# Rework of the expert-choice selection, the one-hot index build, the first row gather and the tail waits in the MoE half of a fused attention and FFN kernel

A Trainium2 kernel in raw Bass, reviewed for correctness before it was run.

## The reference

~~~python
import numpy as np
import jax
import jax.numpy as jnp
def _softmax(x, axis=-1):
    return jax.nn.softmax(x, axis=axis)
def _gelu(x):
    return jax.nn.gelu(x, approximate=True)
def _silu(x):
    return jax.nn.silu(x)
def _sigmoid(x):
    return jax.nn.sigmoid(x)
def _layernorm(x, axis=-1, eps=1e-05):
    m = jnp.mean(x, axis=axis, keepdims=True)
    v = jnp.var(x, axis=axis, keepdims=True)
    return (x - m) / jnp.sqrt(v + eps)
def _scatter_add(tgt, idx, src, axis=0):
    return tgt.at[idx].add(src)
def _segment_sum(src, seg, n):
    return jax.ops.segment_sum(src, seg, n)
kernel_name = 'mk_seq_postln_d1_jaxref_r4_0fdc2e'
def setup_inputs(seed: int=0):
    np.random.seed(seed)
    _w = jnp.asarray
    def _L0_attn_setup():
        import jax, jax.numpy as jnp
        import numpy as np
        LN_EPS = 1e-05
        def _phi(x):
            return jax.nn.elu(x) + 1.0
        key = jax.random.key(seed)
        ks = jax.random.split(key, 5)
        B, N, D = (4, 2048, 256)
        s = 1.0 / np.sqrt(D)
        return {'H': jax.random.normal(ks[0], (B, N, D), dtype=jnp.float32), 'W_qkv': jax.random.normal(ks[1], (3 * D, D), dtype=jnp.float32) * s, 'b_qkv': jax.random.normal(ks[2], (3 * D,), dtype=jnp.float32) * 0.01, 'W_proj': jax.random.normal(ks[3], (D, D), dtype=jnp.float32) * s, 'b_proj': jax.random.normal(ks[4], (D,), dtype=jnp.float32) * 0.01, 'gamma': jnp.ones((D,), dtype=jnp.float32), 'beta': jnp.zeros((D,), dtype=jnp.float32)}
    _L0_attn_in = _L0_attn_setup()
    def _L0_ffn_setup():
        import jax, jax.numpy as jnp
        import numpy as np
        B, S, H = (4, 512, 256)
        E = 8
        GS = 2
        NG = E // GS
        F = int(H * 4 * (2.0 / 3.0))
        key = jax.random.key(seed)
        ks = jax.random.split(key, 7)
        sc_h = 1.0 / np.sqrt(H)
        sc_f = 1.0 / np.sqrt(F)
        return {'x': jax.random.normal(ks[0], (B, S, H), dtype=jnp.float32), 'Wr': jax.random.normal(ks[1], (H, E), dtype=jnp.float32) * sc_h, 'br': jnp.zeros((E,), dtype=jnp.float32), 'W_up': jax.random.normal(ks[2], (NG, H, F), dtype=jnp.float32) * sc_h, 'b_up': jax.random.normal(ks[3], (NG, F), dtype=jnp.float32) * 0.01, 'W_down': jax.random.normal(ks[4], (E, F, H), dtype=jnp.float32) * sc_f, 'b_down': jax.random.normal(ks[5], (E, H), dtype=jnp.float32) * 0.01}
    _L0_ffn_in = _L0_ffn_setup()
    _d = {'L0_attn_H': _L0_attn_in['H'], 'L0_attn_W_qkv': _L0_attn_in['W_qkv'], 'L0_attn_b_qkv': _L0_attn_in['b_qkv'], 'L0_attn_W_proj': _L0_attn_in['W_proj'], 'L0_attn_b_proj': _L0_attn_in['b_proj'], 'L0_attn_gamma': _L0_attn_in['gamma'], 'L0_attn_beta': _L0_attn_in['beta'], 'L0_ffn_Wr': _L0_ffn_in['Wr'], 'L0_ffn_br': _L0_ffn_in['br'], 'L0_ffn_W_up': _L0_ffn_in['W_up'], 'L0_ffn_b_up': _L0_ffn_in['b_up'], 'L0_ffn_W_down': _L0_ffn_in['W_down'], 'L0_ffn_b_down': _L0_ffn_in['b_down']}
    _x0 = _d['L0_attn_H']
    _d['L0_attn_H'] = jax.random.normal(jax.random.fold_in(jax.random.key(seed), 1), (1, 4096, 256), dtype=_x0.dtype)
    del _x0
    return _d
def reference(L0_attn_H, L0_attn_W_qkv, L0_attn_b_qkv, L0_attn_W_proj, L0_attn_b_proj, L0_attn_gamma, L0_attn_beta, L0_ffn_Wr, L0_ffn_br, L0_ffn_W_up, L0_ffn_b_up, L0_ffn_W_down, L0_ffn_b_down):
    def _L0_attn_ref(H, W_qkv, b_qkv, W_proj, b_proj, gamma, beta):
        import jax, jax.numpy as jnp
        import numpy as np
        LN_EPS = 1e-05
        def _phi(x):
            return jax.nn.elu(x) + 1.0
        B, N, D = H.shape
        num_heads = 16
        head_dim = D // num_heads
        residual = H
        qkv = jnp.einsum('bnd,ed->bne', H, W_qkv) + b_qkv
        qkv = qkv.reshape(B, N, 3, num_heads, head_dim).transpose(2, 0, 3, 1, 4)
        q, k, v = (qkv[0], qkv[1], qkv[2])
        q = _phi(q)
        k = _phi(k)
        kv = jnp.einsum('bhnd,bhnv->bhdv', k, v)
        k1 = k.sum(axis=2)
        qkv_out = jnp.einsum('bhnd,bhdv->bhnv', q, kv)
        qk1 = jnp.sum(q * k1[:, :, None, :], axis=-1, keepdims=True)
        out = qkv_out / jnp.clip(qk1, 1e-06, None)
        out = out.reshape(B, N, D)
        out = jnp.einsum('bnd,ed->bne', out, W_proj) + b_proj
        mu = out.mean(axis=-1, keepdims=True)
        var = out.var(axis=-1, keepdims=True)
        out = (out - mu) * jax.lax.rsqrt(var + LN_EPS) * gamma + beta
        return out + residual
    def _L0_ffn_ref(x, Wr, br, W_up, b_up, W_down, b_down):
        import jax, jax.numpy as jnp
        import numpy as np
        B, S, H = (4, 512, 256)
        E = 8
        GS = 2
        NG = E // GS
        F = int(H * 4 * (2.0 / 3.0))
        b, s, h = x.shape
        n_tok = b * s
        k = n_tok // E
        xf = x.reshape(n_tok, h)
        logits = xf @ Wr + br
        Sm = jax.nn.softmax(logits, axis=-1)
        G_t, idx_t = jax.lax.top_k(Sm.T, k)
        G = G_t.T
        idx = idx_t.T
        tokens = xf[idx]
        group = jnp.arange(E) // GS
        Wu = W_up[group]
        bu = b_up[group]
        mid = jax.nn.silu(jnp.einsum('keh,ehf->kef', tokens, Wu) + bu)
        out = jnp.einsum('kef,efh->keh', mid, W_down) + b_down
        y = jnp.zeros_like(xf).at[idx].add(G[..., None] * out)
        return y.reshape(b, s, h)
    x = L0_attn_H
    x = _layernorm(x + _L0_attn_ref(x, L0_attn_W_qkv, L0_attn_b_qkv, L0_attn_W_proj, L0_attn_b_proj, L0_attn_gamma, L0_attn_beta), axis=-1)
    x = _layernorm(x + _L0_ffn_ref(x, L0_ffn_Wr, L0_ffn_br, L0_ffn_W_up, L0_ffn_b_up, L0_ffn_W_down, L0_ffn_b_down), axis=-1)
    return x
_drawn_inputs = setup_inputs
def setup_inputs(seed=0):
    import zlib
    import numpy as np
    out = dict(_drawn_inputs(seed))
    spreads = {'L0_attn_gamma': (1.0, 0.2), 'L0_attn_beta': (0.0, 0.1), 'L0_ffn_br': (0.0, 0.1)}
    factors = {'L0_ffn_b_up': 25.214, 'L0_ffn_b_down': 8.0}
    for name, (base, spread) in spreads.items():
        noise = np.random.default_rng([zlib.crc32(name.encode()), seed]).standard_normal(out[name].shape)
        drawn = base * np.exp(spread * noise) if base else spread * noise
        out[name] = jnp.asarray(drawn.astype(out[name].dtype))
    for name, factor in factors.items():
        out[name] = (out[name] * factor).astype(out[name].dtype)
    return out
~~~

## The kernel before

This version passed the check below.

Parts that the change does not touch are left out, as marked.

~~~python
from contextlib import ExitStack
import numpy as np
import concourse.bass as bass
from concourse import mybir
P = 128
ALU = mybir.AluOpType
ACT = mybir.ActivationFunctionType
AX = mybir.AxisListType
F32 = mybir.dt.float32
BF16 = mybir.dt.bfloat16
I32 = mybir.dt.int32
N = 4096
D = 256
C = D // P
HEADS = 16
HD = D // HEADS
HH = HEADS // C
TB = 4
BLK = TB * P
NT = N // P
NB = NT // TB
E = 8
GS = 2
G = E // GS
F = int(D * 4 * (2.0 / 3.0))
FT = -(-F // P)
FR = F - (FT - 1) * P
KSEL = N // E
KT = KSEL // P
EPS = 1e-5
ROW = D + E
HC = D + 2
CH = 2 * P
NCH = N // CH
BITS = 30
RB = 2
ROUNDS = BITS // RB
LATE = E - GS
NORMS = NT + GS * KT
CAND = (1 << RB) - 1
C_ID, C_HEAD, C_SAME, C_BEFORE, C_IOTA = (P * i for i in range(5))
C_HEAD8 = 5 * P
C_FOUR = C_HEAD8 + HH
C_TILE = C_FOUR + KT
C_PART = C_TILE + NT
C_HALF = C_PART + 1
C_EPS = C_HALF + 2 * TB
C_NEG = C_EPS + 2 * TB
C_PICK = C_NEG + 2 * TB
C_ALL = C_PICK + P
R_BK, R_BP, R_GAMMA, R_BETA = (D * i for i in range(4))
R_BR = 4 * D
R_ALL = R_BR + E
PER = N // 2 // P
PARTS = 3
HALF = PER // TB
def constants():
# ... lines 58 to 73 left out
    return c, np.tile(np.array(steps, np.int32), (P, 1))
def build(nc, x, xt, xtq, wqkv, bq, bv, wp, rows, wr, wup, bup, wdn, cst, steps, out):
    with ExitStack() as ctx:
        def sb(name, shape, dt=F32):
            return ctx.enter_context(nc.sbuf_tensor(name, shape, dt))
        def sem(name):
            return ctx.enter_context(nc.semaphore(name))
        table = nc.dram_tensor("table", [N, ROW], F32, kind="Internal").ap()
        ysum = nc.dram_tensor("ysum", [N, D], F32, kind="Internal").ap()
        ps = ctx.enter_context(nc.psum_tensor("ps", [P, 8, 512], F32))
# ... lines 84 to 124 left out
        pick_parts = sb("pick_parts", [PARTS * 32, P], BF16)
        lg = sb("lg", [P, NT, E])
        mx = sb("mx", [P, NT])
        sm = sb("sm", [P, NT])
        prob = sb("prob", [P, NT, E])
        sv = sb("sv", [P, CH])
        cand = sb("cand", [P, CAND], I32)
        thr = sb("thr", [P, 1 + CAND])
        cnt = sb("cnt", [P, CAND], BF16)
        same = sb("same", [P, P], BF16)
        junk = sb("junk", [P, CAND, CH])
        chosen = sb("chosen", [P, CH])
        place = sb("place", [P, CH])
        above = sb("above", [P, CH])
        equal = sb("equal", [P, CH])
        scan = sb("scan", [P, CH])
        ends = sb("ends", [P, 4])
        need = sb("need", [P, 1])
        slot_i = sb("slot_i", [P, CH], I32)
        part_i = sb("part_i", [P, CH], I32)
        part_f = sb("part_f", [P, CH])
        four_i = sb("four_i", [P, CH], I32)
        four_f = sb("four_f", [P, CH])
        dead = ht_all[:].rearrange("p c n -> p (c n)")
        mid = dead[:, 0:FT * KSEL].rearrange("p (f k) -> p f k", f=FT)
        hot = dead[:, FT * KSEL:FT * KSEL + NT * P // 2].bitcast(BF16).rearrange("p (s k) -> p s k", s=NT)
        spare = sb("spare", [P, 1])
        eq4 = sb("eq4", [P, NT, KT])
        pay = sb("pay", [P, NT, 2, KT], BF16)
        idp = sb("idp", [P, 2 * KT])
        idx = sb("idx", [P, 2, KT], I32)
        idx_add = sb("idx_add", [P, KT], I32)
        gate = sb("gate", [P, 2, KT])
        wup_s = sb("wup_s", [P, C, F])
        wdn_s = sb("wdn_s", [P, FT, D])
        xg = sb("xg", [P, KT, ROW])
        xgt = sb("xgt", [P, C, KSEL])
        yb = sb("yb", [P, KT, D])
        y_late = early[:, 0:KT * D].rearrange("p (j d) -> p j d", j=KT)
        o_late = early[:, KT * D:3 * KT * D].rearrange("p (k j d) -> p k j d", k=GS, j=KT)
        stats = early[:, 3 * KT * D:4 * KT * D]
        fst = stats[:, 0:TB * 6].rearrange("p (t s) -> p t s", t=TB)
        fmv = stats[:, 32:32 + 2 * NORMS].rearrange("p (t s) -> p t s", s=2)
        fve, frs, fmr, fnm = (stats[:, at:at + NORMS] for at in range(32 + 2 * NORMS, 32 + 6 * NORMS, NORMS))
        s_stood = sem("s_stood")
        s_keyw = sem("s_keyw")
        s_rows = sem("s_rows")
        s_wts = sem("s_wts")
        s_ring = [sem(f"s_ring{i}") for i in range(2)]
        s_h = [sem(f"s_h{i}") for i in range(2)]
        s_ht = sem("s_ht")
# ... lines 176 to 222 left out
        s_kept = sem("s_kept")
        s_cand = sem("s_cand")
        s_cnt = sem("s_cnt")
        s_tot = sem("s_tot")
        s_sel = sem("s_sel")
        s_pick = sem("s_pick")
        s_pickmm = sem("s_pickmm")
        s_slot = sem("s_slot")
        s_spare = sem("s_spare")
        s_wup = sem("s_wup")
        s_wdn = sem("s_wdn")
        s_eq4 = sem("s_eq4")
        s_hot = sem("s_hot")
        s_idmm = sem("s_idmm")
        s_idp = sem("s_idp")
        s_idx = sem("s_idx")
        s_gat = sem("s_gat")
        s_gate = sem("s_gate")
        s_xtmm = sem("s_xtmm")
        s_xt = sem("s_xt")
        s_umm = sem("s_umm")
        s_mid = sem("s_mid")
        s_midone = sem("s_midone")
        s_dmm = sem("s_dmm")
        s_y = sem("s_y")
        s_idadd = sem("s_idadd")
        s_ybfree = sem("s_ybfree")
# ... lines 250 to 305 left out
        def _(sp):
            sp.dma_start(wqkv_s[:, :, D:2 * D], wqkv.rearrange("(c p) e -> p c e", p=P)[:, :, D:2 * D]).then_inc(s_keyw, 16)
            def load_block(i, half):
                b = 2 * i + half
                cols = bass.ds(b * BLK, BLK)
                sp.dma_start(ht_ring[:, half], xt_t[:, :, cols]).then_inc(s_ring[half], 16)
                sp.dma_start(h_all[:, bass.ds(b * TB, TB), 0:D], x_t[:, bass.ds(b * TB, TB), :]).then_inc(s_h[half], 16)
            sp.dma_start(ht_ring[:, 0], xt_t[:, :, 0:BLK]).then_inc(s_ring[0], 16)
            sp.dma_start(rw[:], rows).then_inc(s_rows, 16)
# ... lines 315 to 338 left out
            def load_up(g):
                sp.dma_start(wup_s[:], wup[bass.ds(g, 1)].rearrange("g (c p) f -> p (g c) f", p=P)).then_inc(s_wup, 16)
            def load_down(e):
                full = (FT - 1) * P
                sp.dma_start(wdn_s[:, 0:FT - 1, :],
                             wdn[bass.ds(e, 1), 0:full, :].rearrange("g (f p) d -> p (g f) d", p=P)).then_inc(s_wdn, 16)
                sp.dma_start(wdn_s[0:FR + 1, FT - 1:FT, :],
                             wdn[bass.ds(e, 1), full:F + 1, :].rearrange("g p d -> p g d")).then_inc(s_wdn, 16)
            load_up(0)
            load_down(0)
            def store(m, u):
                stand(sp, s_x1, TB * m + (u + 1 + TB))
                tile = TB * m + u
                sp.dma_start(table_t[:, bass.ds(tile, 1), 0:D], x1[:, u:u + 1, :]).then_inc(s_x1out[u], 16)
                sp.dma_start(ysum_t[:, bass.ds(tile, 1), :], x1[:, u:u + 1, :]).then_inc(s_x1out[u], 16)
            def regroup(row, t):
                sp.dma_start(att[:, t % TB:t % TB + 1, :], heads[:, bass.ds(row, 1), :]).then_inc(s_attin[t % TB], 16)
            def move(n, t, kind):
                row = TB * (n - HALF) + t
# ... lines 358 to 378 left out
            with sp.Fori(1, G - 1) as g:
                stand(sp, s_umm, GS * FT * g)
                load_up(g)
                for k in range(GS):
                    stand(sp, s_dmm, GS * KT * g + KT * k)
                    load_down(GS * g + k)
            sp.wait_ge(s_umm, FT * LATE)
            load_up(G - 1)
            sp.wait_ge(s_dmm, KT * LATE)
            load_down(LATE)
            sp.wait_ge(s_ybfree, LATE + 1)
            sp.wait_ge(s_gat, 16 * KT * E)
            sp.wait_ge(s_ylate, 16 * KT)
            for b in range(NB):
                tiles = slice(b * TB, (b + 1) * TB)
                sp.dma_start(h_all[:, tiles, 0:D], ysum_t[:, tiles, :]).then_inc(s_yin[b], 16)
            def store_block(b):
                tiles = slice(b * TB, (b + 1) * TB)
                sp.dma_start(out_t[:, tiles, :], h_all[:, tiles, 0:D]).then_inc(s_out, 16)
            for b in range(2):
                sp.wait_ge(s_fin, TB * (b + 1))
                store_block(b)
            sp.wait_ge(s_dmm, KT * (E - 1))
            load_down(E - 1)
            for b in range(2, NB // 2):
                sp.wait_ge(s_fin, TB * (b + 1))
                store_block(b)
            for b in range(NB // 2, NB - 2):
                sp.wait_ge(s_fin_last, TB * (b - NB // 2 + 1))
                sp.wait_ge(s_ylate, 2 * 16 * KT)
                store_block(b + 2)
                sp.wait_ge(s_fin, TB * (b + 1) + KT)
                store_block(b)
            sp.wait_ge(s_late, 16 * GS * KT)
        @block.tensor
        def _(pe):
            def keys(i, j, kind):
                bank = j % 2
                if has(kind, j, 0):
# ... lines 418 to 523 left out
            pe.wait_ge(s_prob, 1)
            for h in range(2):
                mm = pe.transpose(ps[:, 0, h * P:(h + 1) * P], prob[:, h * NCH:(h + 1) * NCH, :].rearrange("p i e -> p (i e)"), ident)
            mm.then_inc(s_svmm, 1)
            with pe.Fori(0, ROUNDS // 5) as turn:
                for k in range(5):
                    pe.wait_ge(s_cnt, 5 * turn + (k + 1))
                    pe.matmul(ps[:, 1, 0:CAND], same[:], cnt[:], start=True, stop=True).then_inc(s_tot, 1)
            pe.wait_ge(s_sel, 1)
            pe.matmul(ps[:, 1, 0:1], cs[:, C_SAME:C_SAME + P], ends[:, 0:1], start=True, stop=True)
            pe.matmul(ps[:, 1, 1:2], cs[:, C_BEFORE:C_BEFORE + P], scan[:, CH - 1:CH], start=True, stop=True).then_inc(s_tot, 1)
            pe.wait_ge(s_sel, 2)
            pe.matmul(ps[:, 1, 0:1], cs[:, C_BEFORE:C_BEFORE + P], place[:, CH - 1:CH], start=True, stop=True).then_inc(s_tot, 1)
            pe.wait_ge(s_pick, 8)
            for h in range(2):
                mm = pe.transpose(ps[:, 0, h * P:(h + 1) * P], scan[:, h * P:(h + 1) * P], ident)
            mm.then_inc(s_pickmm, 1)
            def lists(e):
                pe.wait_ge(s_hot, e + 1)
                for s in range(NT):
                    mm = pe.matmul(ps[:, 6, 0:2 * KT], hot[:, s, :], pay[:, s].rearrange("p w k -> p (w k)"),
                                   start=(s == 0), stop=(s == NT - 1))
                mm.then_inc(s_idmm, 1)
            def turn(e):
                pe.wait_ge(s_gat, 16 * KT * e + 16 * KT)
                for c in range(C):
                    for k in range(KT):
                        mm = pe.transpose(ps[:, 2 + c, k * P:(k + 1) * P], xg[:, k, c * P:(c + 1) * P], ident)
                mm.then_inc(s_xtmm, 1)
            def expert(g, k, last):
                e = GS * g + k
                if not last:
                    lists(e + 1)
                pe.wait_ge(s_xt, C * e + C)
                if k == 0:
                    pe.wait_ge(s_wup, 16 * g + 16)
                for f in range(FT):
                    width = P if f < FT - 1 else FR
                    pe.wait_ge(s_mid, e * FT + (f + 1))
                    for c in range(C):
                        mm = pe.matmul(ps[0:width, f % 2, :], wup_s[:, c, f * P:f * P + width], xgt[:, c, :],
# ... lines 565 to 569 left out
                for j in range(KT):
# ... lines 571 to 575 left out
                        pe.wait_ge(s_y, e * KT + (j + 1))
                    for f in range(FT):
                        rows_ = P if f < FT - 1 else FR + 1
                        if j == 0:
                            pe.wait_ge(s_mid, e * FT + (f + 3))
                        mm = pe.matmul(ps[:, bank, 0:D], mid[0:rows_, f, j * P:(j + 1) * P], wdn_s[0:rows_, f, :],
                                       start=(f == 0), stop=(f == FT - 1))
                    mm.then_inc(s_dmm, 1)
            lists(0)
            turn(0)
            pe.wait_ge(s_midone, 1)
            with pe.Fori(0, G - 1) as g:
                for k in range(GS):
                    expert(g, k, False)
            for k in range(GS):
                expert(G - 1, k, k == GS - 1)
        @block.vector
        def _(dve):
            dve.memset(h_all[:, :, D:HC], 1.0).then_inc(s_ones, 1)
            dve.sem_inc(s_kx, 2)
            def keys(i, j, kind):
                if has(kind, j, 0):
# ... lines 598 to 600 left out
                    dve.tensor_tensor(kx[:, j % 2, :].rearrange("p (u d) -> p u d", u=2),
                                      ps[:, j % 2, :].rearrange("p (u d) -> p u d", u=2),
                                      rw[:, R_BK:R_BK + D].unsqueeze(1).to_broadcast([P, 2, D]), ALU.add).then_inc(s_kx, 1)
                if has(kind, j, 1):
                    dve.wait_ge(s_kexp, 4 * i + j)
                    b = (j - 1) % 2
                    dve.scalar_tensor_tensor(out=key[:, (j - 1) % 4].rearrange("p u d -> p (u d)"), in0=kx[:, b, :], scalar=0.0,
                                             in1=kexp[:, b, :], op0=ALU.max, op1=ALU.add).then_inc(s_key, 1)
                if kind in ("loop", "last"):
                    double(4 * i + (j - 4))
            def double(pair):
                dve.wait_ge(s_khmm, pair + 1)
                tiles = h_all[:, bass.ds(2 * pair, 2), 0:D]
                dve.scalar_tensor_tensor(out=tiles, in0=tiles, scalar=2.0,
                                         in1=rw[:, R_BETA:R_BETA + D].unsqueeze(1).to_broadcast([P, 2, D]),
                                         op0=ALU.mult, op1=ALU.add).then_inc(s_x2b, 1)
            dve.wait_ge(s_rows, 16)
            dve.tensor_copy(bp_parts[:], rw[0:PARTS * 32, R_BP:R_BP + D]).then_inc(s_parts, 1)
            done = 1
            for part in range(1, PARTS):
                at = slice(32 * part, 32 * part + 32)
                src = rw[at, R_BP:R_BP + D]
                for _ in range(part):
                    dve.wait_ge(s_parts, done)
                    dve.tensor_tensor(bp_left[at, :], src, bp_parts[at, :], ALU.subtract).then_inc(s_parts, 1)
                    dve.wait_ge(s_parts, done + 1)
                    dve.tensor_copy(bp_parts[at, :], bp_left[at, :]).then_inc(s_parts, 1)
# ... lines 628 to 630 left out
            def make_q(n, half):
# ... lines 632 to 634 left out
                dve.scalar_tensor_tensor(out=qt[:, :, cols], in0=qexp[:, :, cols], scalar=1.0, in1=qrel[:, :, cols],
                                         op0=ALU.min, op1=ALU.add).then_inc(s_q, 1)
            dve.wait_ge(s_khmm, NT // 2)
            for c in range(C):
# ... lines 639 to 649 left out
            dve.tensor_tensor(kvk[:, :, 0:P], ps[:, 6, 0:D].rearrange("p (c v) -> p c v", c=C),
                              cs[:, C_HEAD:C_HEAD + P].unsqueeze(1).to_broadcast([P, C, P]), ALU.mult).then_inc(s_kv, 1)
            dve.tensor_copy(pick_parts[:], cs[0:PARTS * 32, C_PICK:C_PICK + P]).then_inc(s_parts, 1)
            def tokens(n, t, kind):
                tile = TB * (n - HALF) + t
                if has_row(kind, t, 3):
# ... lines 656 to 659 left out
                    dve.scalar_tensor_tensor(out=us[:, u, :], in0=zg[:, u, :], scalar=rstd[:, u:u + 1],
                                             in1=h_all[:, bass.ds(tile - 3, 1), 0:D].rearrange("p a d -> p (a d)"),
                                             op0=ALU.mult, op1=ALU.add).then_inc(s_us, 1)
                    dve.wait_ge(s_us, tile - 2)
                    dve.bn_stats(st[:, 1, :], us[:, u, :]).then_inc(s_st2, 1)
                if attends(kind):
                    dve.wait_ge(s_amm, TB * n + (t + 1))
                    bank = ps[:, 2 + t % 2, 0:C * (P + HH)].rearrange("p (c w) -> p c w", c=C)
                    dve.tensor_scalar(den[:, t].rearrange("p (c h) -> p c h", c=C), bank[:, :, P:P + HH], 1e-6, None,
                                      ALU.max).then_inc(s_den, 1)
                    dve.wait_ge(s_den, 2 * TB * n + (2 * t + 1))
                    dve.reciprocal(rden[:, t, :], den[:, t, :]).then_inc(s_den, 1)
# ... lines 672 to 682 left out
                if attends(kind):
# ... lines 684 to 686 left out
                    dve.tensor_tensor(heads[:, PER * w:PER * (w + 1), :].rearrange("p (c h) (j d) -> p c h j d", c=C, j=PER)[:, :, :, j, :].rearrange("p c h j d -> p c h (j d)"),
                                      bank[:, :, 0:P].rearrange("p c (h d) -> p c h d", h=HH),
                                      rden[:, t, :].rearrange("p (c h) -> p c h", c=C).unsqueeze(3).to_broadcast([P, C, HH, HD]),
                                      ALU.mult).then_inc(s_att, 1)
                if prefetches(kind) and t >= TB // 2:
                    make_q(n + 1, t - TB // 2)
                if kind == "attend" and t == TB - 1:
                    double(n + (NT // 2 - HALF))
                if has_row(kind, t, 1):
                    dve.wait_ge(s_mv, tile)
                    dve.scalar_tensor_tensor(out=zg[:, u, :], in0=z_bank, scalar=mv[:, u, 0:1], in1=rw[:, R_GAMMA:R_GAMMA + D],
                                             op0=ALU.subtract, op1=ALU.mult).then_inc(s_zg, 1)
            dve.sem_inc(s_att, 2)
            dve.sem_inc(s_zg, 2)
# ... lines 701 to 703 left out
            dve.tensor_tensor(lg[:], ps[:, 7, 0:NT * E].rearrange("p (s e) -> p s e", e=E),
                              rw[:, R_BR:R_BR + E].unsqueeze(1).to_broadcast([P, NT, E]), ALU.add).then_inc(s_lg, 1)
            dve.wait_ge(s_lg, 1)
            dve.tensor_reduce(mx[:], lg[:], AX.X, ALU.max).then_inc(s_soft, 1)
            dve.wait_ge(s_soft, 1)
            dve.tensor_tensor(prob[:], lg[:], mx[:].unsqueeze(2).to_broadcast(wide), ALU.subtract).then_inc(s_soft, 1)
            dve.wait_ge(s_exp, 1)
            dve.tensor_reduce(sm[:], lg[:], AX.X, ALU.add).then_inc(s_soft, 1)
            dve.wait_ge(s_soft, 3)
            dve.reciprocal(mx[:], sm[:]).then_inc(s_soft, 1)
            dve.wait_ge(s_soft, 4)
            dve.tensor_tensor(prob[:], lg[:], mx[:].unsqueeze(2).to_broadcast(wide), ALU.mult).then_inc(s_prob, 1)
            dve.memset(thr[:], 0.0).then_inc(s_thr, 1)
            dve.tensor_copy(same[:], cs[:, C_SAME:C_SAME + P])
            dve.memset(mid[0:64, FT - 1, :], 1.0).then_inc(s_midone, 1)
            dve.wait_ge(s_svmm, 1)
            dve.tensor_copy(sv[:], ps[:, 0, 0:CH]).then_inc(s_cand, 1)
            def search(r):
                dve.wait_ge(s_thr, r + 1)
                dve.tensor_tensor(cand[:], thr[:, 0:1].bitcast(I32).to_broadcast([P, CAND]), stp[:, bass.ds(r * CAND, CAND)],
                                  ALU.bitwise_or).then_inc(s_cand, 1)
                dve.wait_ge(s_cand, r + 2)
                for q in range(CAND):
                    last = dve.tensor_scalar(junk[:, q, :], sv[:], cand[:, q:q + 1].bitcast(F32), 0.0, ALU.is_ge, ALU.add,
                                             accum_out=cnt[:, q:q + 1])
                last.then_inc(s_cnt, 1)
                dve.wait_ge(s_tot, r + 1)
                dve.scalar_tensor_tensor(out=thr[:, 1:1 + CAND], in0=ps[:, 1, 0:CAND], scalar=KSEL - 0.5,
                                         in1=cand[:].bitcast(F32), op0=ALU.is_ge, op1=ALU.mult).then_inc(s_kept, 1)
                dve.wait_ge(s_kept, r + 1)
                dve.tensor_reduce(thr[:, 0:1], thr[:], AX.X, ALU.max).then_inc(s_thr, 1)
            with dve.Fori(0, ROUNDS // 5) as turn:
                for k in range(5):
                    search(5 * turn + k)
            dve.wait_ge(s_thr, ROUNDS + 1)
            dve.tensor_scalar(above[:], sv[:], thr[:, 0:1], 0.0, ALU.is_gt, ALU.add, accum_out=ends[:, 0:1])
            dve.tensor_scalar(equal[:], sv[:], thr[:, 0:1], None, ALU.is_equal).then_inc(s_pick, 1)
            dve.wait_ge(s_pick, 1)
            dve.tensor_tensor_scan(scan[:], equal[:], equal[:], 0.0, ALU.add, ALU.max).then_inc(s_sel, 1)
            dve.wait_ge(s_tot, ROUNDS + 1)
            dve.tensor_copy(ends[:, 1:3], ps[:, 1, 0:2]).then_inc(s_pick, 1)
            dve.wait_ge(s_pick, 2)
            dve.tensor_tensor(need[:], ends[:, 1:2], ends[:, 2:3], ALU.add).then_inc(s_pick, 1)
            dve.wait_ge(s_pick, 3)
            dve.tensor_scalar(junk[:, 0, :], scan[:], need[:, 0:1], float(KSEL), ALU.add, ALU.is_le).then_inc(s_pick, 1)
            dve.wait_ge(s_pick, 4)
            dve.tensor_tensor(junk[:, 1, :], junk[:, 0, :], equal[:], ALU.mult).then_inc(s_pick, 1)
            dve.wait_ge(s_pick, 5)
            dve.tensor_tensor(chosen[:], junk[:, 1, :], above[:], ALU.add).then_inc(s_pick, 1)
            dve.wait_ge(s_pick, 6)
            dve.tensor_tensor_scan(place[:], chosen[:], chosen[:], 0.0, ALU.add, ALU.max).then_inc(s_sel, 1)
            dve.wait_ge(s_tot, ROUNDS + 2)
            dve.tensor_copy(ends[:, 3:4], ps[:, 1, 0:1]).then_inc(s_pick, 1)
            dve.wait_ge(s_pick, 7)
            dve.scalar_tensor_tensor(out=scan[:], in0=place[:], scalar=ends[:, 3:4], in1=chosen[:],
                                     op0=ALU.add, op1=ALU.mult).then_inc(s_pick, 1)
            dve.wait_ge(s_pickmm, 1)
            dve.tensor_scalar(slot_i[:], ps[:, 0, 0:CH], -1.0, None, ALU.add).then_inc(s_slot, 1)
            dve.wait_ge(s_slot, 1)
            dve.tensor_scalar(part_i[:], slot_i[:], KT.bit_length() - 1, None, ALU.arith_shift_right).then_inc(s_slot, 1)
            dve.tensor_scalar(four_i[:], slot_i[:], KT - 1, None, ALU.bitwise_and).then_inc(s_slot, 1)
            dve.wait_ge(s_slot, 3)
            dve.tensor_copy(part_f[:], part_i[:]).then_inc(s_slot, 1)
            dve.tensor_copy(four_f[:], four_i[:]).then_inc(s_slot, 1)
            dve.wait_ge(s_slot, 5)
            def spread(e):
                shape = [P, NT, KT]
                part = part_f[:].rearrange("p (s e) -> p s e", e=E)[:, :, bass.ds(e, 1)]
                four = four_f[:].rearrange("p (s e) -> p s e", e=E)[:, :, bass.ds(e, 1)]
                dve.tensor_tensor(eq4[:], four.to_broadcast(shape),
                                  cs[:, C_FOUR:C_FOUR + KT].unsqueeze(1).to_broadcast(shape), ALU.is_equal).then_inc(s_eq4, 1)
                dve.wait_ge(s_eq4, e + 1)
                dve.tensor_tensor(pay[:, :, 0, :], eq4[:], cs[:, C_TILE:C_TILE + NT].unsqueeze(2).to_broadcast(shape), ALU.mult)
                dve.tensor_scalar(pay[:, :, 1, :], eq4[:], cs[:, C_PART:C_PART + 1], None, ALU.mult)
                dve.tensor_tensor(hot, part.to_broadcast([P, NT, P]),
                                  cs[:, C_IOTA:C_IOTA + P].unsqueeze(1).to_broadcast([P, NT, P]), ALU.is_equal).then_inc(s_hot, 1)
            def numbers(e, k):
                dve.wait_ge(s_idmm, e + 1)
                dve.tensor_copy(idp[:], ps[:, 6, 0:2 * KT]).then_inc(s_idp, 1)
                dve.wait_ge(s_idp, e + 1)
                dve.scalar_tensor_tensor(out=idx[:, k, :], in0=idp[:, 0:KT], scalar=float(P), in1=idp[:, KT:2 * KT],
                                         op0=ALU.mult, op1=ALU.add).then_inc(s_idx, 1)
            def gates(e, k):
                dve.wait_ge(s_gat, 16 * KT * e + 16 * KT)
                dve.tensor_copy(gate[:, k, :].unsqueeze(2), xg[:, :, bass.ds(D + e, 1)]).then_inc(s_gate, 1)
            def expert(g, k):
                e = GS * g + k
                numbers(e + 1, 1 - k)
                spread(e + 2)
                gates(e + 1, 1 - k)
                dve.wait_ge(s_ybfree, e + 1)
                dve.tensor_copy(idx_add[:], idx[:, k, :]).then_inc(s_idadd, 1)
                for j in range(KT):
                    dve.wait_ge(s_dmm, KT * e + (j + 1))
                    dve.tensor_scalar(yb[:, j, :], ps[:, 4 + j % 2, 0:D], gate[:, k, j:j + 1], None, ALU.mult).then_inc(s_y, 1)
            dve.sem_inc(s_y, 2)
            spread(0)
            numbers(0, 0)
            spread(1)
            gates(0, 0)
            with dve.Fori(0, G - 1) as g:
                for k in range(GS):
                    expert(g, k)
            def moments(done, first, row, count):
                if done:
                    dve.wait_ge(s_fmv, done)
                for t in range(count):
                    dve.bn_stats(fst[:, t, :], row(t)).then_inc(s_fst, 1)
                for t in range(count):
                    dve.wait_ge(s_fst, done + t + 1)
                    dve.bn_aggr(fmv[:, first + t, :], fst[:, t, :]).then_inc(s_fmv, 1)
            def block_moments(b, done):
                dve.wait_ge(s_yin[b], 16)
                moments(done, b * TB, lambda t: h_all[:, b * TB + t, 0:D], TB)
            def late_sum(e, j):
                bank = (4, 5, 2, 3)[j] if e == E - 1 else 4 + j % 2
                dve.wait_ge(s_dmm, KT * e + (j + 1))
                dve.scalar_tensor_tensor(out=yb[:, j, :], in0=ps[:, bank, 0:D], scalar=gate[:, e - LATE, j:j + 1],
                                         in1=y_late[:, j, :], op0=ALU.mult, op1=ALU.add).then_inc(s_y, 1)
            numbers(E - 1, 1)
            gates(E - 1, 1)
            dve.wait_ge(s_add, 16 * KT * LATE)
            dve.wait_ge(s_ylate, 16 * KT)
            late_sum(LATE, 0)
            for j in range(1, KT):
# ... lines 829 to 835 left out
            for tile in range(NT - 2 * TB, NT):
                dve.wait_ge(s_frs, tile + KT + 1)
                dve.tensor_scalar(h_all[:, tile, 0:D], h_all[:, tile, 0:D], fmv[:, tile, 0:1], frs[:, tile:tile + 1],
                                  ALU.subtract, ALU.mult).then_inc(s_fin_last, 1)
            dve.wait_ge(s_ylate, 2 * 16 * KT)
            dve.wait_ge(s_fin, NT // 2 + KT)
            for j in range(KT):
# ... lines 843 to 846 left out
        def _(act):
# ... lines 848 to 861 left out
            def tokens(n, t, kind):
# ... lines 863 to 865 left out
                if first < last:
                    act.wait_ge(s_turnmm, tile + 1)
                    act.copy(turned[:, t, first:last, :].rearrange("p c k -> p (c k)"), ps[:, 4, first * P:last * P]).then_inc(s_turned, 1)
                if has_row(kind, t, 4):
                    act.wait_ge(s_shift2, tile - 3)
# ... lines 871 to 875 left out
                    queries(n + 1, t)
            act.sem_inc(s_turned, 1)
            act.sem_inc(s_x1, TB)
            act.wait_ge(s_wts, 16 * 9)
            for m in range(C):
                queries(0, m)
            tile_steps(act, tokens)
            act.wait_ge(s_soft, 2)
            act.activation(lg[:], prob[:], ACT.Exp).then_inc(s_exp, 1)
            act.activation(spare[:], cs[:, C_PART:C_PART + 1], ACT.Silu).then_inc(s_spare, 1)
            def turn(e):
                act.wait_ge(s_xtmm, e + 1)
                for c in range(C):
                    act.copy(xgt[:, c, :], ps[:, 2 + c, :]).then_inc(s_xt, 1)
            def up(g, e, f):
                width = P if f < FT - 1 else FR
                stand(act, s_umm, FT * e + (f + 1))
                act.activation(mid[0:width, f, :], ps[0:width, f % 2, :], ACT.Silu,
                               bias=bup_s[0:width, bass.ds(g, 1), f:f + 1].rearrange("p a f -> p (a f)")).then_inc(s_mid, 1)
            def expert(g, k, last):
                e = GS * g + k
# ... lines 897 to 925 left out
        def _(pool):
            def tokens(n, t, kind):
                tile = TB * (n - HALF) + t
                if has_row(kind, t, 3):
                    u = (t - 3) % TB
                    pool.wait_ge(s_mv2, tile - 2)
                    pool.tensor_tensor(ve2[:, u:u + 1], mv2[:, u, 1:2], cs[:, C_EPS:C_EPS + 1], ALU.add).then_inc(s_ve2, 1)
                    pool.tensor_tensor(nm[:, u:u + 1], mv2[:, u, 0:1], cs[:, C_NEG:C_NEG + 1], ALU.mult).then_inc(s_nm, 1)
                    pool.wait_ge(s_ve2, tile - 2)
                    pool.tensor_tensor(rstd2[:, u:u + 1], ve2[:, u:u + 1], cs[:, C_HALF:C_HALF + 1], ALU.pow).then_inc(s_rs2, 1)
                    pool.wait_ge(s_nm, tile - 2)
                    pool.wait_ge(s_rs2, tile - 2)
                    pool.tensor_tensor(shift2[:, u:u + 1], nm[:, u:u + 1], rstd2[:, u:u + 1], ALU.mult).then_inc(s_shift2, 1)
                if has_row(kind, t, 1):
                    u = (t - 1) % TB
                    pool.wait_ge(s_mv, tile)
                    pool.tensor_tensor(ve[:, u:u + 1], mv[:, u, 1:2], cs[:, C_EPS:C_EPS + 1], ALU.add).then_inc(s_ve, 1)
                    pool.wait_ge(s_ve, tile)
                    pool.tensor_tensor(rstd[:, u:u + 1], ve[:, u:u + 1], cs[:, C_HALF:C_HALF + 1], ALU.pow).then_inc(s_rs, 1)
            pool.wait_ge(s_wts, 16 * 9)
            tile_steps(pool, tokens)
            for t in range(TB):
                pool.wait_ge(s_x1out[t], 32 * NB + 32)
            pool.wait_ge(s_probout, 16)
            def gather(e, k, slot_used):
                if slot_used:
                    pool.wait_ge(s_xtmm, e)
                    pool.wait_ge(s_gate, e)
                stand(pool, s_idx, e + 1)
                for j in range(KT):
                    pool.indirect_dma_start(out=xg[:, j, :], out_offset=None, in_=table[:, :],
                                            in_offset=bass.IndirectOffsetOnAxis(ap=idx[:, k, j:j + 1], axis=0)).then_inc(s_gat, 16)
            def add_rows(e):
                pool.wait_ge(s_y, KT * e + (KT + 2))
                stand(pool, s_idadd, e + 1)
                for j in range(KT):
                    pool.indirect_dma_start(out=ysum[:, :], out_offset=bass.IndirectOffsetOnAxis(ap=idx_add[:, j:j + 1], axis=0),
                                            in_=yb[:, j, :], in_offset=None, compute_op=ALU.add).then_inc(s_add, 16)
            pool.sem_inc(s_ybfree, 1)
            gather(0, 0, False)
            gather(1, 1, True)
            with pool.Fori(0, G - 1) as g:
                for k in range(GS):
# ... lines 969 to 972 left out
                    pool.sem_inc(s_ybfree, 1)
            def factors(done, first, count):
                at = slice(first, first + count)
                pool.wait_ge(s_fmv, done + count)
                pool.tensor_tensor(fve[:, at], fmv[:, at, 1], cs[:, C_EPS:C_EPS + count], ALU.add).then_inc(s_fve, count)
                pool.wait_ge(s_fve, done + count)
                pool.tensor_tensor(frs[:, at], fve[:, at], cs[:, C_HALF:C_HALF + count], ALU.pow).then_inc(s_frs, count)
                pool.wait_ge(s_frs, done + count)
                pool.tensor_tensor(fmr[:, at], fmv[:, at, 0], frs[:, at], ALU.mult).then_inc(s_fmr, count)
                pool.wait_ge(s_fmr, done + count)
                pool.tensor_tensor(fnm[:, at], fmr[:, at], cs[:, C_NEG:C_NEG + count], ALU.mult).then_inc(s_fnm, count)
            def late_rows(k):
                for j in range(KT):
                    pool.indirect_dma_start(out=y_late[:, j, :], out_offset=None, in_=ysum[:, :],
                                            in_offset=bass.IndirectOffsetOnAxis(ap=idx[:, k, j:j + 1], axis=0)).then_inc(s_ylate, 16)
            pool.wait_ge(s_ybfree, LATE + 1)
            late_rows(0)
# ... lines 990 to 994 left out
            for j in range(KT):
                pool.indirect_dma_start(out=ysum[:, :], out_offset=bass.IndirectOffsetOnAxis(ap=idx[:, 0, j:j + 1], axis=0),
                                        in_=yb[:, j, :], in_offset=None).then_inc(s_into, 16)
            factors(KT * TB, NT, KT)
            for b in range(KT, NB, 2):
# ... lines 1000 to 1002 left out
            def late_out(k, j):
                pool.wait_ge(s_fin, (NT - 2 * TB + KT if k else NT // 2) + j + 1)
                pool.indirect_dma_start(out=out[:, :], out_offset=bass.IndirectOffsetOnAxis(ap=idx[:, k, j:j + 1], axis=0),
                                        in_=o_late[:, k, j, :], in_offset=None).then_inc(s_late, 16)
            pool.wait_ge(s_out, 16 * NB)
            for j in range(KT):
# ... lines 1009 to 1013 left out
def kernel(L0_attn_H, L0_attn_W_qkv, L0_attn_b_qkv, L0_attn_W_proj, L0_attn_b_proj, L0_attn_gamma, L0_attn_beta,
# ... lines 1015 to 1043 left out
    for name, a in ins.items():
        a = np.ascontiguousarray(a)
        arrays[name] = a
        args.append(nc.dram_tensor(name, a.shape, mybir.dt.from_np(a.dtype), kind="ExternalInput").ap())
    args.append(nc.dram_tensor("out", (N, D), F32, kind="ExternalOutput").ap())
# ... lines 1049 to 1052 left out
~~~

## The change

The change shortens the serial path between the threshold search and the first expert. Ranks come from two scans and one pair of bf16 matmuls instead of a chain of two PE round trips. The one-hot matrix is built from packed bf16 operands against a table that ScalarE prepares ahead of time. The first gather signals each of its four pieces separately so that PE can start transposing at once, and one wait in SP's final store loop is dropped.

~~~diff
--- before.py
+++ after.py
@@ -130,25 +130,30 @@
         sv = sb("sv", [P, CH])
         cand = sb("cand", [P, CAND], I32)
         thr = sb("thr", [P, 1 + CAND])
         cnt = sb("cnt", [P, CAND], BF16)
+        totals = sb("totals", [P, 2], BF16)
         same = sb("same", [P, P], BF16)
+        before = sb("before", [P, P], BF16)
         junk = sb("junk", [P, CAND, CH])
         chosen = sb("chosen", [P, CH])
         place = sb("place", [P, CH])
         above = sb("above", [P, CH])
         equal = sb("equal", [P, CH])
-        scan = sb("scan", [P, CH])
+        nabove = sb("nabove", [P, CH])
+        nequal = sb("nequal", [P, CH])
+        capped = junk[:, 0, :]
+        taken = junk[:, 1, :]
         ends = sb("ends", [P, 4])
         need = sb("need", [P, 1])
         slot_i = sb("slot_i", [P, CH], I32)
         part_i = sb("part_i", [P, CH], I32)
-        part_f = sb("part_f", [P, CH])
+        part_f = sb("part_f", [P, E, NT], BF16)
         four_i = sb("four_i", [P, CH], I32)
         four_f = sb("four_f", [P, CH])
         dead = ht_all[:].rearrange("p c n -> p (c n)")
         mid = dead[:, 0:FT * KSEL].rearrange("p (f k) -> p f k", f=FT)
-        hot = dead[:, FT * KSEL:FT * KSEL + NT * P // 2].bitcast(BF16).rearrange("p (s k) -> p s k", s=NT)
+        hot = dead[:, FT * KSEL:FT * KSEL + NT * P // 2].bitcast(BF16).rearrange("p (k s) -> p k s", s=NT)
         spare = sb("spare", [P, 1])
         eq4 = sb("eq4", [P, NT, KT])
         pay = sb("pay", [P, NT, 2, KT], BF16)
         idp = sb("idp", [P, 2 * KT])
@@ -162,8 +167,9 @@
         yb = sb("yb", [P, KT, D])
         y_late = early[:, 0:KT * D].rearrange("p (j d) -> p j d", j=KT)
         o_late = early[:, KT * D:3 * KT * D].rearrange("p (k j d) -> p k j d", k=GS, j=KT)
         stats = early[:, 3 * KT * D:4 * KT * D]
+        iotas = early[:, 4 * KT * D:4 * KT * D + P * NT // 2].bitcast(BF16).rearrange("p (k s) -> p k s", s=NT)
         fst = stats[:, 0:TB * 6].rearrange("p (t s) -> p t s", t=TB)
         fmv = stats[:, 32:32 + 2 * NORMS].rearrange("p (t s) -> p t s", s=2)
         fve, frs, fmr, fnm = (stats[:, at:at + NORMS] for at in range(32 + 2 * NORMS, 32 + 6 * NORMS, NORMS))
         s_stood = sem("s_stood")
@@ -228,16 +234,18 @@
         s_pick = sem("s_pick")
         s_pickmm = sem("s_pickmm")
         s_slot = sem("s_slot")
         s_spare = sem("s_spare")
+        s_iotas = sem("s_iotas")
         s_wup = sem("s_wup")
         s_wdn = sem("s_wdn")
         s_eq4 = sem("s_eq4")
         s_hot = sem("s_hot")
         s_idmm = sem("s_idmm")
         s_idp = sem("s_idp")
         s_idx = sem("s_idx")
         s_gat = sem("s_gat")
+        s_first = [sem(f"s_first{j}") for j in range(KT)]
         s_gate = sem("s_gate")
         s_xtmm = sem("s_xtmm")
         s_xt = sem("s_xt")
         s_umm = sem("s_umm")
@@ -386,9 +394,9 @@
             load_up(G - 1)
             sp.wait_ge(s_dmm, KT * LATE)
             load_down(LATE)
             sp.wait_ge(s_ybfree, LATE + 1)
-            sp.wait_ge(s_gat, 16 * KT * E)
+            sp.wait_ge(s_gat, 16 * KT * (E - 1))
             sp.wait_ge(s_ylate, 16 * KT)
             for b in range(NB):
                 tiles = slice(b * TB, (b + 1) * TB)
                 sp.dma_start(h_all[:, tiles, 0:D], ysum_t[:, tiles, :]).then_inc(s_yin[b], 16)
@@ -404,9 +412,8 @@
                 sp.wait_ge(s_fin, TB * (b + 1))
                 store_block(b)
             for b in range(NB // 2, NB - 2):
                 sp.wait_ge(s_fin_last, TB * (b - NB // 2 + 1))
-                sp.wait_ge(s_ylate, 2 * 16 * KT)
                 store_block(b + 2)
                 sp.wait_ge(s_fin, TB * (b + 1) + KT)
                 store_block(b)
             sp.wait_ge(s_late, 16 * GS * KT)
@@ -529,26 +536,27 @@
                 for k in range(5):
                     pe.wait_ge(s_cnt, 5 * turn + (k + 1))
                     pe.matmul(ps[:, 1, 0:CAND], same[:], cnt[:], start=True, stop=True).then_inc(s_tot, 1)
             pe.wait_ge(s_sel, 1)
-            pe.matmul(ps[:, 1, 0:1], cs[:, C_SAME:C_SAME + P], ends[:, 0:1], start=True, stop=True)
-            pe.matmul(ps[:, 1, 1:2], cs[:, C_BEFORE:C_BEFORE + P], scan[:, CH - 1:CH], start=True, stop=True).then_inc(s_tot, 1)
-            pe.wait_ge(s_sel, 2)
-            pe.matmul(ps[:, 1, 0:1], cs[:, C_BEFORE:C_BEFORE + P], place[:, CH - 1:CH], start=True, stop=True).then_inc(s_tot, 1)
-            pe.wait_ge(s_pick, 8)
+            pe.matmul(ps[:, 1, 0:1], same[:], totals[:, 0:1], start=True, stop=True)
+            pe.matmul(ps[:, 1, 1:3], before[:], totals[:], start=True, stop=True).then_inc(s_tot, 1)
+            pe.wait_ge(s_pick, 11)
             for h in range(2):
-                mm = pe.transpose(ps[:, 0, h * P:(h + 1) * P], scan[:, h * P:(h + 1) * P], ident)
+                mm = pe.transpose(ps[:, 0, h * P:(h + 1) * P], place[:, h * P:(h + 1) * P], ident)
             mm.then_inc(s_pickmm, 1)
             def lists(e):
                 pe.wait_ge(s_hot, e + 1)
                 for s in range(NT):
-                    mm = pe.matmul(ps[:, 6, 0:2 * KT], hot[:, s, :], pay[:, s].rearrange("p w k -> p (w k)"),
+                    mm = pe.matmul(ps[:, 6, 0:2 * KT], hot[:, :, s], pay[:, s].rearrange("p w k -> p (w k)"),
                                    start=(s == 0), stop=(s == NT - 1))
                 mm.then_inc(s_idmm, 1)
-            def turn(e):
-                pe.wait_ge(s_gat, 16 * KT * e + 16 * KT)
-                for c in range(C):
-                    for k in range(KT):
+            def turn(e, first=False):
+                if not first:
+                    pe.wait_ge(s_gat, 16 * KT * e)
+                for k in range(KT):
+                    if first:
+                        pe.wait_ge(s_first[k], 16)
+                    for c in range(C):
                         mm = pe.transpose(ps[:, 2 + c, k * P:(k + 1) * P], xg[:, k, c * P:(c + 1) * P], ident)
                 mm.then_inc(s_xtmm, 1)
             def expert(g, k, last):
                 e = GS * g + k
@@ -581,9 +589,9 @@
                         mm = pe.matmul(ps[:, bank, 0:D], mid[0:rows_, f, j * P:(j + 1) * P], wdn_s[0:rows_, f, :],
                                        start=(f == 0), stop=(f == FT - 1))
                     mm.then_inc(s_dmm, 1)
             lists(0)
-            turn(0)
+            turn(0, True)
             pe.wait_ge(s_midone, 1)
             with pe.Fori(0, G - 1) as g:
                 for k in range(GS):
                     expert(g, k, False)
@@ -714,8 +722,9 @@
             dve.wait_ge(s_soft, 4)
             dve.tensor_tensor(prob[:], lg[:], mx[:].unsqueeze(2).to_broadcast(wide), ALU.mult).then_inc(s_prob, 1)
             dve.memset(thr[:], 0.0).then_inc(s_thr, 1)
             dve.tensor_copy(same[:], cs[:, C_SAME:C_SAME + P])
+            dve.tensor_copy(before[:], cs[:, C_BEFORE:C_BEFORE + P])
             dve.memset(mid[0:64, FT - 1, :], 1.0).then_inc(s_midone, 1)
             dve.wait_ge(s_svmm, 1)
             dve.tensor_copy(sv[:], ps[:, 0, 0:CH]).then_inc(s_cand, 1)
             def search(r):
@@ -735,57 +744,62 @@
             with dve.Fori(0, ROUNDS // 5) as turn:
                 for k in range(5):
                     search(5 * turn + k)
             dve.wait_ge(s_thr, ROUNDS + 1)
-            dve.tensor_scalar(above[:], sv[:], thr[:, 0:1], 0.0, ALU.is_gt, ALU.add, accum_out=ends[:, 0:1])
-            dve.tensor_scalar(equal[:], sv[:], thr[:, 0:1], None, ALU.is_equal).then_inc(s_pick, 1)
+            dve.tensor_scalar(above[:], sv[:], thr[:, 0:1], 0.0, ALU.is_gt, ALU.add, accum_out=totals[:, 0:1]).then_inc(s_pick, 1)
+            dve.tensor_scalar(equal[:], sv[:], thr[:, 0:1], 0.0, ALU.is_equal, ALU.add, accum_out=totals[:, 1:2]).then_inc(s_sel, 1)
             dve.wait_ge(s_pick, 1)
-            dve.tensor_tensor_scan(scan[:], equal[:], equal[:], 0.0, ALU.add, ALU.max).then_inc(s_sel, 1)
+            dve.tensor_tensor_scan(nabove[:], above[:], above[:], 0.0, ALU.add, ALU.max).then_inc(s_pick, 1)
+            dve.wait_ge(s_sel, 1)
+            dve.tensor_tensor_scan(nequal[:], equal[:], equal[:], 0.0, ALU.add, ALU.max).then_inc(s_pick, 1)
             dve.wait_ge(s_tot, ROUNDS + 1)
-            dve.tensor_copy(ends[:, 1:3], ps[:, 1, 0:2]).then_inc(s_pick, 1)
-            dve.wait_ge(s_pick, 2)
-            dve.tensor_tensor(need[:], ends[:, 1:2], ends[:, 2:3], ALU.add).then_inc(s_pick, 1)
-            dve.wait_ge(s_pick, 3)
-            dve.tensor_scalar(junk[:, 0, :], scan[:], need[:, 0:1], float(KSEL), ALU.add, ALU.is_le).then_inc(s_pick, 1)
+            dve.tensor_copy(ends[:, 0:3], ps[:, 1, 0:3]).then_inc(s_pick, 1)
             dve.wait_ge(s_pick, 4)
-            dve.tensor_tensor(junk[:, 1, :], junk[:, 0, :], equal[:], ALU.mult).then_inc(s_pick, 1)
+            dve.tensor_scalar(ends[:, 3:4], ends[:, 0:1], -1.0, float(KSEL), ALU.mult, ALU.add).then_inc(s_pick, 1)
             dve.wait_ge(s_pick, 5)
-            dve.tensor_tensor(chosen[:], junk[:, 1, :], above[:], ALU.add).then_inc(s_pick, 1)
+            dve.tensor_tensor(need[:], ends[:, 3:4], ends[:, 2:3], ALU.subtract).then_inc(s_pick, 1)
+            dve.tensor_scalar(capped, nequal[:], ends[:, 2:3], ends[:, 3:4], ALU.add, ALU.min).then_inc(s_pick, 1)
             dve.wait_ge(s_pick, 6)
-            dve.tensor_tensor_scan(place[:], chosen[:], chosen[:], 0.0, ALU.add, ALU.max).then_inc(s_sel, 1)
-            dve.wait_ge(s_tot, ROUNDS + 2)
-            dve.tensor_copy(ends[:, 3:4], ps[:, 1, 0:1]).then_inc(s_pick, 1)
+            dve.scalar_tensor_tensor(out=taken, in0=nequal[:], scalar=need[:, 0:1], in1=equal[:],
+                                     op0=ALU.is_le, op1=ALU.mult).then_inc(s_pick, 1)
             dve.wait_ge(s_pick, 7)
-            dve.scalar_tensor_tensor(out=scan[:], in0=place[:], scalar=ends[:, 3:4], in1=chosen[:],
-                                     op0=ALU.add, op1=ALU.mult).then_inc(s_pick, 1)
+            dve.scalar_tensor_tensor(out=place[:], in0=nabove[:], scalar=ends[:, 1:2], in1=capped,
+                                     op0=ALU.add, op1=ALU.add).then_inc(s_pick, 1)
+            dve.wait_ge(s_pick, 8)
+            dve.tensor_tensor(chosen[:], taken, above[:], ALU.add).then_inc(s_pick, 1)
+            dve.wait_ge(s_pick, 10)
+            dve.tensor_tensor(place[:], place[:], chosen[:], ALU.mult).then_inc(s_pick, 1)
             dve.wait_ge(s_pickmm, 1)
             dve.tensor_scalar(slot_i[:], ps[:, 0, 0:CH], -1.0, None, ALU.add).then_inc(s_slot, 1)
             dve.wait_ge(s_slot, 1)
             dve.tensor_scalar(part_i[:], slot_i[:], KT.bit_length() - 1, None, ALU.arith_shift_right).then_inc(s_slot, 1)
             dve.tensor_scalar(four_i[:], slot_i[:], KT - 1, None, ALU.bitwise_and).then_inc(s_slot, 1)
             dve.wait_ge(s_slot, 3)
-            dve.tensor_copy(part_f[:], part_i[:]).then_inc(s_slot, 1)
+            dve.tensor_copy(part_f[:], part_i[:].rearrange("p (s e) -> p e s", e=E)).then_inc(s_slot, 1)
             dve.tensor_copy(four_f[:], four_i[:]).then_inc(s_slot, 1)
             dve.wait_ge(s_slot, 5)
             def spread(e):
                 shape = [P, NT, KT]
-                part = part_f[:].rearrange("p (s e) -> p s e", e=E)[:, :, bass.ds(e, 1)]
+                part = part_f[:, bass.ds(e, 1), :]
                 four = four_f[:].rearrange("p (s e) -> p s e", e=E)[:, :, bass.ds(e, 1)]
                 dve.tensor_tensor(eq4[:], four.to_broadcast(shape),
                                   cs[:, C_FOUR:C_FOUR + KT].unsqueeze(1).to_broadcast(shape), ALU.is_equal).then_inc(s_eq4, 1)
                 dve.wait_ge(s_eq4, e + 1)
                 dve.tensor_tensor(pay[:, :, 0, :], eq4[:], cs[:, C_TILE:C_TILE + NT].unsqueeze(2).to_broadcast(shape), ALU.mult)
                 dve.tensor_scalar(pay[:, :, 1, :], eq4[:], cs[:, C_PART:C_PART + 1], None, ALU.mult)
-                dve.tensor_tensor(hot, part.to_broadcast([P, NT, P]),
-                                  cs[:, C_IOTA:C_IOTA + P].unsqueeze(1).to_broadcast([P, NT, P]), ALU.is_equal).then_inc(s_hot, 1)
+                dve.tensor_tensor(hot, part.to_broadcast([P, P, NT]), iotas, ALU.is_equal).then_inc(s_hot, 1)
             def numbers(e, k):
                 dve.wait_ge(s_idmm, e + 1)
                 dve.tensor_copy(idp[:], ps[:, 6, 0:2 * KT]).then_inc(s_idp, 1)
                 dve.wait_ge(s_idp, e + 1)
                 dve.scalar_tensor_tensor(out=idx[:, k, :], in0=idp[:, 0:KT], scalar=float(P), in1=idp[:, KT:2 * KT],
                                          op0=ALU.mult, op1=ALU.add).then_inc(s_idx, 1)
-            def gates(e, k):
-                dve.wait_ge(s_gat, 16 * KT * e + 16 * KT)
+            def gates(e, k, first=False):
+                if first:
+                    for j in range(KT):
+                        dve.wait_ge(s_first[j], 16)
+                else:
+                    dve.wait_ge(s_gat, 16 * KT * e)
                 dve.tensor_copy(gate[:, k, :].unsqueeze(2), xg[:, :, bass.ds(D + e, 1)]).then_inc(s_gate, 1)
             def expert(g, k):
                 e = GS * g + k
                 numbers(e + 1, 1 - k)
@@ -796,12 +810,13 @@
                 for j in range(KT):
                     dve.wait_ge(s_dmm, KT * e + (j + 1))
                     dve.tensor_scalar(yb[:, j, :], ps[:, 4 + j % 2, 0:D], gate[:, k, j:j + 1], None, ALU.mult).then_inc(s_y, 1)
             dve.sem_inc(s_y, 2)
+            dve.wait_ge(s_iotas, 1)
             spread(0)
             numbers(0, 0)
             spread(1)
-            gates(0, 0)
+            gates(0, 0, True)
             with dve.Fori(0, G - 1) as g:
                 for k in range(GS):
                     expert(g, k)
             def moments(done, first, row, count):
@@ -881,8 +896,9 @@
                 queries(0, m)
             tile_steps(act, tokens)
             act.wait_ge(s_soft, 2)
             act.activation(lg[:], prob[:], ACT.Exp).then_inc(s_exp, 1)
+            act.copy(iotas, cs[:, C_IOTA:C_IOTA + P].unsqueeze(2).to_broadcast([P, P, NT])).then_inc(s_iotas, 1)
             act.activation(spare[:], cs[:, C_PART:C_PART + 1], ACT.Silu).then_inc(s_spare, 1)
             def turn(e):
                 act.wait_ge(s_xtmm, e + 1)
                 for c in range(C):
@@ -953,9 +969,9 @@
                     pool.wait_ge(s_gate, e)
                 stand(pool, s_idx, e + 1)
                 for j in range(KT):
                     pool.indirect_dma_start(out=xg[:, j, :], out_offset=None, in_=table[:, :],
-                                            in_offset=bass.IndirectOffsetOnAxis(ap=idx[:, k, j:j + 1], axis=0)).then_inc(s_gat, 16)
+                                            in_offset=bass.IndirectOffsetOnAxis(ap=idx[:, k, j:j + 1], axis=0)).then_inc(s_gat if slot_used else s_first[j], 16)
             def add_rows(e):
                 pool.wait_ge(s_y, KT * e + (KT + 2))
                 stand(pool, s_idadd, e + 1)
                 for j in range(KT):
~~~

## The check

The check is the build for the chip, then a run in the instruction-level simulator with its race detector on. The run must end, and the outputs must be finite and agree with the reference within bounds. The ways it can end:

A. it passes
B. a data race: two accesses to the same memory (SBUF, PSUM or DRAM) that nothing orders, a PSUM bank conflict among them
C. a semaphore race: a wait that different increments can meet, or an increment or clear that is not ordered with a wait and can change what the wait sees
D. deadlock or hang: instructions wait on each other for ever, whether the build finds the cycle, the simulator stops, or the run times out
E. NaN or inf turns up in an output or on the way
F. wrong values: finite, but they differ from the reference by more than the check allows
G. a read of memory that was never written or still holds another tile's data, or an access out of bounds
H. the build refuses the kernel: no space, an operand or instruction that the hardware rules do not allow, or a check of the builder such as low-precision accumulation
I. the chip stops the program with an error

## The review, before the run

**Selection arithmetic.** `ends[:, 0:3]` holds T (the count above the threshold for the expert), the earlier chunks' above count and their equal count. `ends[:, 3:4]` is 512 − T.
- `taken` keeps an equal element when its local rank is at most 512 − T − before_equal.
- The rank is `nabove + ends1 + min(nequal + ends2, 512 − T)`. For a chosen element this equals the inclusive count that the old scan over `chosen` gave. Unchosen elements become 0, hence slot −1.
- `totals` in bf16 holds at most 256, which is exact. `same` and `before` hold 0 and 1, and sums are fp32 in PSUM. `cnt` already used a bf16 `accum_out`.

**`s_pick`.** The increments are:
- above 1, nabove 2, nequal 3, ends copy 4, 512 − T 5
- need 6, capped 7, taken 8, place 9, chosen 10, product 11

Each DVE wait (1, 4, 5, 6, 7, 8, 10) covers its operands. PE waits for 11 before transposing `place`. `s_sel` now has one increment and only waits for 1. `s_tot` ends at 16 and DVE waits for `ROUNDS + 1` = 16.

**PE reads of `totals` and `before`.** `totals[:, 0:1]` and `before` carry no increment that PE waits on directly. Both precede the `equal` instruction, which increments `s_sel`, on the same in-order engine. `same` and the first two `cnt` columns already rely on this.

**Bank 1.** The second `start=True` matmul clears bits but not column 0's data, as in the old 0:1 then 1:2 pair. DVE's last search read of the bank precedes `s_sel`. PE next touches bank 0, then uses bank 1 only in the experts.

**One-hot layout.** `part_f` is `[P, E, NT]`, filled through `"p (s e) -> p e s"`, with values −1 to 127 exact in bf16. `hot` is k-major and PE reads `hot[:, :, s]`, 128 columns at step 32. The byte range is unchanged. `numbers(e+1)` still waits for `s_idmm` before `spread(e+2)` overwrites `hot` and `pay`.

**Gather counts.** Gather 0 puts 16 on each `s_first[j]`. Gathers 1 to 7 put 64 each on `s_gat`, 448 in all.
- `turn(e)` and `gates(e)` wait for 64·e, and SP waits for 16·4·7 = 448.
- Gather e+1 is issued only after `s_xtmm` and `s_gate`, so no wait can be met early.
- `gates(0, 0, True)` waits for all four pieces. PE waits for piece k before reading `xg[:, k]`.
- The reuse of `xg` and `idx` keeps its ordering.

**Swapped transpose loops.** Banks 2 and 3 are now written alternately. PE has already waited for `s_xt` at `C*e + C`, so ACT has finished with both before the next turn.

**Dropped SP wait on `s_ylate`.** `store_block(b + 2)` reads `h_all` rows ordered by `s_fin_last`. `late_out` still waits for `s_out` 16·NB. SP does not touch `y_late`, and DVE keeps its own `s_ylate` wait.

**Least trusted: `iotas` in `early[:, 4096:6144]`.** It avoids `y_late`, `o_late` and `stats`, which end at 4096. ACT writes it after `s_soft` reaches 2, and DVE reads it after `s_iotas`.
- Compute accesses from the key and token phases reach that point through PE and DVE order.
- An unfinished DMA store out of this range would need a wait that covers it before ACT's write. The definition of `early` is not visible.
- The key-phase buffers (ring 2048, `kx` 1024, `kneg` 1024, `kexp` 1024, `key` 2048 if all fp32) add up to 7168, which fits the name and covers this extent. Their readers are all finished by then.

**Build.** SBUF grows by about 0.8 KiB per partition and semaphores by five. Broadcast and dynamic slice forms match ones already accepted. Spare SBUF cannot be counted from the visible lines.

Chances: A 86%, B 4%, C 1%, D 2%, E 0.5%, F 2%, G 1%, H 3%, I 0.5%.

Forecast: A.

## The result

The version passed the check.

## Which parts matter

Each of these was run through the same check:

- the change without its part at lines 766 to 787 (from `dve.tensor_copy(part_f[:], part_i[:]).then_inc(s_slot, 1)`) of the kernel before: was refused by the build ("ValueError: Input dims and shape must have the same length. input_dims = [["p"], ["s", "e"]], input_shape = [128, 8, 32] /   line 1062, in kernel: build(nc, *args) /   line 600, in build: @block.vector")

## Why

The version passed the whole check with the race detector on. One partial run is shown. Everything else below is read from the code.

**Layout of the one-hot build.** `part_f` is now `[P, E, NT]`. The copy `part_i[:].rearrange("p (s e) -> p e s", e=E)` permutes the values, and `spread` takes `part_f[:, bass.ds(e, 1), :]`. `iotas[p, k, s]` equals k, so `hot[:, k, s]` compares the part at s with k, and PE reads `hot[:, :, s]` to match.
- Parts run from −1 to 127, exact in bf16. An unchosen token has −1 and matches no column.
- With lines 766 to 787 left as before, the build refused a `"p (s e)"` view of shape `[128, 8, 32]`. That is the shape of `part_f`, so the declaration and its readers must change together.
- The old flat copy precedes `spread` in the DVE block, and the message shown is not about it. A flat copy beside the new `spread` would give permuted parts unless something later refused it (not run).

**Gather counts.** Gather 0 signals `s_first[j]`. Gathers 1 to 7 add 64 each to `s_gat`, 448 in all. `turn(e)` and `gates(e)` wait for 64·e, and SP waits for `16 * KT * (E - 1)` = 448.
- Had SP kept 512, its wait could never be met (not run).
- Had `turn(1)` kept 128, there would be a cycle. On PE that wait stands before the transposes that raise `s_xtmm` to 2. On Pool, gather 2's `pool.wait_ge(s_xtmm, e)` stands before its DMAs. PE would need gather 2 and Pool would need `turn(1)` (not run).

**One semaphore per piece.** PE starts on piece k after `pe.wait_ge(s_first[k], 16)`. The Trainium skill's page "DMA: Bandwidth & Descriptors" says a partial count on a semaphore shared by DMAs in flight can be met by a later DMA's increments. A single semaphore with waits of 16·(k+1) would therefore have been unsound (not run). Later gathers share `s_gat` safely, because each is waited for in full and the next is issued only after `s_xtmm` and `s_gate`.

**Rank arithmetic.** The inclusive rank is `nabove + ends1 + min(nequal + ends2, 512 − T)`, and multiplying by `chosen` zeroes the rest. The totals are at most 256, exact in bf16.

**`s_pick`.** It reaches 11 at the masking product, and PE waits for 11. A wait of 10 would let PE transpose `place` while the product still rewrites it (not run).

**`totals` and `before`.** `before` and `totals[:, 0:1]` are written before the `equal` instruction that raises `s_sel`, on the same in-order engine; that instruction itself writes `totals[:, 1:2]`.

**PSUM bank 1.** The second `start=True` matmul writes columns 1 to 2. It clears written-bits only, so column 0 keeps T for DVE to copy.

**`iotas`.** It occupies `early[:, 4096:6144]`, past `stats`, which ends at 4096. ACT writes it after `s_soft` reaches 2, and DVE reads it only after `dve.wait_ge(s_iotas, 1)`. The pass shows that the detector found no unordered earlier use of that range. The definition of `early` is not printed, so the ordering line cannot be named.

**Not settled.** No run left out the other parts, such as the dropped `s_ylate` wait on SP. Its safety is read from `s_fin_last` ordering the rows stored and `s_out` ordering `late_out`. No timing is shown.

## On a chip

No chip run is shown, so neither the speed gain nor the behaviour of real DMA completions is established. The new waits fit the DMA page, which makes only a full count proof that data has landed; that the simulator lets partial completions interleave as a chip does is shown by nothing here.

## The review in hindsight

The review forecast A, and the version passed. Two counts bear most on it: the list of `s_pick` increments up to 11 set against every DVE and PE wait, and "Gathers 1 to 7 put 64 each on `s_gat`, 448 in all" set against the three waits that use it. The rank formula was also compared with the count the old scan gave, which spoke against wrong values from the ranks.

The layout change was followed through the copy, the order of `hot` and the PE read. The partial run bears out one link, between the declaration of `part_f` and its view in `spread`.

Its least trusted place, `iotas` inside `early`, held. The review said openly that the definition of `early` was not visible, so the doubt was fairly placed.

One point was left thin. It counted `s_first[j]` but did not say why four semaphores are needed: a shared one with a wait per piece could be satisfied by another piece's increments. This did not affect the forecast.

## What to carry to other kernels

When a buffer's layout changes, follow the declaration, the writer and every reader as one unit; here the build refused the new shape under an old view. When one producer moves off a shared semaphore, recompute every wait on it, on all engines, against the new total. To consume several DMAs piece by piece while they are in flight, give each its own semaphore, because a partial count on a shared one does not say which data has landed.
